# A change to a kernel

A Trainium2 kernel in raw Bass. Each change is traced through the code before it is run; then its result is given, and at the end why.

## The inputs

From the reference program:

~~~python
kernel_name = 'mk_pixart_resid_d2_seqx_r8_27b010'
~~~

The reference program's inputs, by name, type and shape:

~~~text
x: float32 [16, 128, 128]
ctx_1024: float32 [16, 128, 128]
condB_tau: float32 [16]
fside_BxS2_0: float32 [16, 128]
L0_xcond_Wq: float32 [128, 128]
L0_xcond_bq: float32 [128]
L0_xcond_Wk: float32 [128, 128]
L0_xcond_bk: float32 [128]
L0_xcond_Wv: float32 [128, 128]
L0_xcond_bv: float32 [128]
L0_xcond_Wo: float32 [128, 128]
L0_xcond_bo: float32 [128]
L0_ffn_Wg: float32 [128, 8]
L0_ffn_W1: float32 [8, 128, 512]
L0_ffn_b1: float32 [8, 512]
L0_ffn_W2: float32 [8, 512, 128]
L0_ffn_b2: float32 [8, 128]
L1_xcond_Wq: float32 [128, 128]
L1_xcond_bq: float32 [128]
L1_xcond_Wk: float32 [128, 128]
L1_xcond_bk: float32 [128]
L1_xcond_Wv: float32 [128, 128]
L1_xcond_bv: float32 [128]
L1_xcond_Wo: float32 [128, 128]
L1_xcond_bo: float32 [128]
L1_ffn_Wg: float32 [128, 8]
L1_ffn_bg: float32 [8]
L1_ffn_W1: float32 [8, 128, 512]
L1_ffn_b1: float32 [8, 512]
L1_ffn_W2: float32 [8, 512, 128]
L1_ffn_b2: float32 [8, 128]
~~~

## The kernel

This version passes the check below. Parts that the changes do not touch are left out, as marked.

~~~python
from contextlib import ExitStack
import numpy as np
import concourse.bass as bass
from concourse import mybir
F32 = mybir.dt.float32
F32R = mybir.dt.float32r
ALU = mybir.AluOpType
ACT = mybir.ActivationFunctionType
AX = mybir.AxisListType
P = 128
LAYERS = 2
BATCHES = 16
GROUP = 4
GROUPS = BATCHES // GROUP
GT = GROUP * P
TOKENS = BATCHES * P
HEADS = 16
HD = P // HEADS
HG = 4
HROWS = P // HG
UNITS = HG
EXPERTS = 8
FF = 512
FC = FF // P
LN_EPS = 1e-5
GATE_EPS = 1e-12
SOFTMAX_SCALE = 1.0 / float(np.sqrt(HD))
MISC_BANKS = 3
H_BANKS = 2
VW = 16
HW = 32
Y_BANKS = 2
ROW_ONE, ROW_MAX = 3 * HD, 3 * HD + 2
B1_ROWS = EXPERTS * FC
MISC = ("wT", "rT", "ctxT", "xT1", "qp", "kp", "vp", "qs", "ks", "mT", "pT", "oT", "wo", "xT2", "lg", "gT",
        "acc")
def attention_order(layer):
    def piece(g, *names):
        return [(n, layer, g) if isinstance(n, str) else (n[0], layer, g, n[1]) for n in names]
# ... lines 40 to 44 left out
    yield from piece(1, "ln1a")
    yield from piece(0, *[(k, j) for k in ("ks", "qs") for j in range(HG)])
    yield from piece(1, "ln1b")
    grouped = [("ln1a", -7, 0), ("ln1b", -7, 2), ("bo", -7, 2), ("xT1", -7, 3), ("kp", -5, 2), ("qp", -5, 3), ("vp", -3, 3)]
    grouped += [((k, j), at, j) for j in range(HG) for k, at in (("ks", -4), ("qs", -3))]
    grouped += [("ctxT", -5, 0)] if layer == 0 else []
    second = [("xT1", -2, 0), ("kp", -2, 3), ("qp", -1, 0), ("vp", 1, 3)]
    second += [(("ks", j), at, i) for j, (at, i) in enumerate(((-1, 1), (-1, 3), (0, 0), (0, 1)))]
    second += [(("qs", j), at, i) for j, (at, i) in enumerate(((0, 2), (0, 3), (1, 0), (1, 1)))]
    second += [("ctxT", -2, 2)] if layer == 0 else []
    singles = [(-2, 1, ("vp", layer, 0)), (-2, 2, ("bo", layer, 0)), (-1, 0, ("bo", layer, 1))]
    singles += [(0, 3, ("wT", 1, 0)), (2, 3, ("w0", 0, 0))] if layer == 0 else [(-1, 2, ("acc", layer - 1, GROUPS - 1))]
    done = [("ln2a", 6, 0), ("ln2b", 6, 2), ("xT2", 6, 3), ("lg", 7, 2), ("lg2", 8, 0), ("lg3", 8, 1), ("gT", 8, 3)]
    for s in range(-2, BATCHES + 2):
# ... lines 59 to 66 left out
        for name, at, i in second:
            if s == at:
                between[i] += piece(1, name)
        for at, i, single in singles:
            if s == at:
                between[i].append(single)
        for i in range(UNITS):
            if s + 2 < BATCHES:
                yield ("A", layer, s + 2, i)
            if 0 <= s < BATCHES and i:
                yield ("B", layer, s, i - 1)
            if i == 2 and 0 <= s + 1 < BATCHES:
                yield ("mT", layer, s + 1)
            if 1 <= s <= BATCHES:
                yield ("PV", layer, s - 1, i)
# ... lines 82 to 84 left out
ATTENTION = [list(attention_order(layer)) for layer in range(LAYERS)]
def slots_of(layer):
    last, g = EXPERTS // 2 - 1, GROUPS - 1
    slots = {(0, -1, 0): [("pT", layer, BATCHES - 1)], (0, -1, 1): [("oT", layer, BATCHES - 1)],
             (0, -1, 2): [("wo", layer, BATCHES - 1)], (0, -1, 3): [("ln2a", layer, g)]}
    for k, c, kind in ((0, 1, "ln2b"), (0, 3, "xT2"), (1, 0, "lg"), (1, 1, "lg2"), (1, 2, "lg3"), (1, 3, "gT")):
        slots[(0, k, c)] = [(kind, layer, g)]
    for k in range(GROUPS - 1):
        slots[(last, GROUPS + 1 + k, 3)] = [("acc", layer, k)]
    if layer + 1 < LAYERS:
        for k, c, kind in ((1, 0, "kp"), (1, 1, "vp"), (6, 0, "ln1a"), (6, 2, "ln1b"), (7, 0, "xT1"), (7, 1, "qp")):
# ... lines 96 to 99 left out
SLOTS = [slots_of(layer) for layer in range(LAYERS)]
IN_SLOTS = {piece for slots in SLOTS for pieces in slots.values() for piece in pieces}
ORDER = [[piece for piece in order if piece not in IN_SLOTS] for order in ATTENTION]
SEQUENCE = []
# ... lines 104 to 106 left out
MISC_USE = {piece: n for n, piece in enumerate(p for p in SEQUENCE if p[0] in MISC)}
def build(nc, gates_dram, x, ctx_in, tau, delta, wts, b1, bqk, bv, bo, wg, bg, w1, w2, b2, out):
    stack = ExitStack()
    with stack:
        def sb(name, shape, dt=F32):
            return stack.enter_context(nc.sbuf_tensor(name, shape, dt))
        def sem(name):
            return stack.enter_context(nc.semaphore(name))
        def f32(ap):
            return ap.bitcast(F32)
        X = sb("X", [P, BATCHES, P])
        ctx_raw = sb("ctx_raw", [P, BATCHES, P])
        ctx_hi, ctx_lo = sb("ctx_hi", [P, TOKENS], F32R), sb("ctx_lo", [P, TOKENS], F32R)
        xt_hi, xt_lo = sb("xt_hi", [P, TOKENS], F32R), sb("xt_lo", [P, TOKENS], F32R)
        w_hi, w_lo = sb("w_hi", [P, LAYERS, 4, P], F32R), sb("w_lo", [P, LAYERS, 4, P], F32R)
        cols = sb("cols", [P, P])
        B2_ROW = LAYERS * (B1_ROWS + 2)
        N_ROWS = B2_ROW + LAYERS * EXPERTS
        ident = sb("ident", [P, P])
# ... lines 126 to 142 left out
        part_hi, part_lo = sb("part_hi", [P, 2, GT], F32R), sb("part_lo", [P, 2, GT], F32R)
        big = sb("big", [P, 2, 2, HG, GT], F32R)
        k_apart = sb("k_apart", [P, 2, HG, HG, P], F32R)
        q2 = sb("q2", [P, 2, HG, P], F32R)
        probs = sb("probs", [P, 2, UNITS, HG, P])
        w_raw, rows_raw = probs[:, 0:LAYERS, 0, :, :], probs[:, 0, 1, 0, :]
        delta_raw, delta_sc = probs[0:BATCHES, 0, 1, 1, :], probs[0:BATCHES, 0, 1, 2, :]
        delta_hi, delta_lo = probs[0:BATCHES, 1, 1, 0, :], probs[0:BATCHES, 1, 1, 1, :]
        v_sb = sb("v_sb", [P, 2, GROUP, HEADS, VW])
# ... lines 152 to 161 left out
        before = cmp_ge
        rank = sb("rank", [P, GROUP, EXPERTS])
        gates = sb("gates", [P, GROUP, EXPERTS])
        gates_t = ctx_raw[0:EXPERTS, :, :].rearrange("p b d -> p (b d)")
        hidden = probs[:, 0, 0:2, :, :].rearrange("p s j l -> p s (j l)")
        gate_all = probs[:, 1, 0:2, :, :].rearrange("p s j l -> p s (j l)")
        weighted = sb("weighted", [P, 2, GT])
        def acc(g):
            return probs[:, g // 2, 2 + g % 2, :, :].rearrange("p j l -> p (j l)")
        w1_raw, w2_raw = sb("w1_raw", [P, 2, FF]), sb("w2_raw", [P, 2, FC, P])
        w1_hi, w1_lo = sb("w1_hi", [P, 2, FF], F32R), sb("w1_lo", [P, 2, FF], F32R)
        w2_hi, w2_lo = sb("w2_hi", [P, 2, FC, P], F32R), sb("w2_lo", [P, 2, FC, P], F32R)
        bank = [stack.enter_context(nc.psum_tensor(f"bank{n}", [P, 512], F32)) for n in range(8)]
        a_bank, b_bank, pv_bank, misc_bank = bank[0:2], bank[2:4], bank[4], bank[5:8]
        h_bank, y_bank = bank[0:2], bank[2:4]
# ... lines 177 to 179 left out
        in_ctx = [sem(f"in_ctx{g}") for g in range(GROUPS)]
# ... lines 181 to 190 left out
        full_ready, part_hi_ready, part_lo_ready = sem("full_ready"), sem("part_hi_ready"), sem("part_lo_ready")
        a_full, a_free, b_full, b_free = sem("a_full"), sem("a_free"), sem("b_full"), sem("b_free")
        k_apart_ready = [sem(f"k_apart_ready{n}") for n in range(2)]
        max_ready = sem("max_ready")
        pv_full, pv_free, attn_ready = sem("pv_full"), sem("pv_free"), sem("attn_ready")
        shifted_ready, exp_ready, gates_ready = sem("shifted_ready"), sem("exp_ready"), sem("gates_ready")
        compared, before_ready = sem("compared"), sem("before_ready")
        dve_step, act_step, pool_step = sem("dve_step"), sem("act_step"), sem("pool_step")
        w_load = [sem(f"w_load{s}") for s in range(2)]
        w_hi_ready = sem("w_hi_ready")
        w1_ready, w2_ready = sem("w1_ready"), sem("w2_ready")
        h_full, h_free = sem("h_full"), sem("h_free")
        hh_ready, hl_ready, pl_ready = sem("hh_ready"), sem("hl_ready"), sem("pl_ready")
        y_full, y_free = sem("y_full"), sem("y_free")
        gates_out = sem("gates_out")
        gate_all_ready = [sem(f"gate_all_ready{n}") for n in range(2)]
        weighted_ready, acc_ready = sem("weighted_ready"), sem("acc_ready")
        def hidden_part(part, slot):
            return big[:, slot, part, :, :]
        def q_tile(g):
            return big[:, g % 2, 0, :, :]
        def k_tile(g):
            return big[:, g % 2, 1, :, :]
        def misc(piece):
            n = MISC_USE[piece]
            return misc_bank[n % MISC_BANKS], n
        def wait_full(eng, n):
            eng.wait_ge(misc_full, n + 1)
        def wait_done(eng, piece):
            n = MISC_USE[piece]
            eng.wait_ge(misc_done[n % MISC_BANKS], n // MISC_BANKS + 1)
        def done(n):
            return misc_done[n % MISC_BANKS]
        UPL = BATCHES * UNITS
        HPL = EXPERTS * GROUPS * FC
        YPL = EXPERTS * GROUPS
        block = stack.enter_context(nc.Block())
        @block.sync
        def _(sp):
            def load_tokens(g):
                bs = slice(g * GROUP, (g + 1) * GROUP)
                sp.dma_start(X[:, bs, :], x[bs].rearrange("b t d -> t b d")).then_inc(in_x[g], 16)
                if g:
                    sp.dma_start(ctx_raw[:, bs, :], ctx_in[bs].rearrange("b t d -> t b d")).then_inc(in_ctx[g], 16)
            def load_weights(layer):
                for k in range(4):
                    sp.dma_start(w_raw[:, layer, k, :], wts[layer][k]).then_inc(in_w[layer], 16)
            load_tokens(0)
            sp.dma_start(delta_raw[:, :], delta).then_inc(in_delta, 16)
            sp.dma_start(tau_raw[:, :], tau.partition_broadcast(P)).then_inc(in_delta, 16)
            load_weights(0)
            load_tokens(1)
            def load_expert(layer, e, slot):
                sp.dma_start(w1_raw[:, slot, :], w1[layer][e]).then_inc(w_load[slot], 16)
                sp.dma_start(w2_raw[:, slot, :, :], w2[layer][e].rearrange("(c p) d -> p c d", p=P)).then_inc(w_load[slot], 16)
            sp.wait_ge(delta_ready, 1)
            sp.wait_ge(const_ready, ZERO_EXTRA)
            for i in range(HG):
                for k, src in enumerate((delta_hi[:, :], delta_lo[:, :])):
                    r = HROWS * i + ROW_ONE + k
                    sp.dma_start(f32(k_extra[r:r + 1, :]), src).then_inc(extra_ready, 16)
            for layer in range(LAYERS):
                sp.dma_start(bo_all[:, layer, :], bo[layer].partition_broadcast(P)).then_inc(in_small, 16)
                sp.dma_start(bv_all[:, layer, :], bv[layer].partition_broadcast(P)).then_inc(in_small, 16)
                sp.dma_start(wg_raw[:, layer, :], wg[layer]).then_inc(in_small, 16)
            sp.dma_start(bg_all[:, :], bg.partition_broadcast(P)).then_inc(in_small, 16)
            for layer in range(LAYERS):
                for b in range(BATCHES):
                    n = layer * BATCHES + b
                    if n == 0:
                        sp.wait_ge(const_ready, N_CONST)
                    if b % GROUP == 0:
                        for j in range(HG):
                            wait_done(sp, ("ks", layer, b // GROUP, j))
                    if n >= 2:
                        sp.wait_ge(a_full, (n - 1) * UNITS)
                    at = slice((b % GROUP) * P, (b % GROUP + 1) * P)
                    for i in range(HG):
                        rows = slice(HROWS * i, HROWS * (i + 1))
                        sp.dma_start(f32(k_apart[rows, n % 2, :, i, :]), f32(k_tile(b // GROUP)[rows, :, at]))\
                          .then_inc(k_apart_ready[n % 2], 16)
                    if n == 1:
                        load_weights(1)
                        for g in range(2, GROUPS):
                            load_tokens(g)
                        for slot in range(2):
                            load_expert(0, slot, slot)
                def store_gates(g):
                    wait_done(sp, ("gT", layer, g))
                    ts = slice(g * GT, (g + 1) * GT)
                    sp.dma_start(gates_dram[layer][:, ts], gates_t[:, ts]).then_inc(gates_out, 16)
                def spread_gates(it, slot, g):
                    u = slot * GROUPS + g
                    sp.wait_ge(y_free, it * (2 * GROUPS) + (layer * YPL + u + 1))
                    sp.dma_start(gate_all[:, u % 2, :],
                                 gates_dram[layer][it * 2 + slot, g * GT:(g + 1) * GT].partition_broadcast(P))\
                      .then_inc(gate_all_ready[u % 2], 16)
                def expert_pair(it):
                    for slot in range(2):
                        for g in range(GROUPS):
                            if isinstance(it, int) and it == 0 and slot == 0:
                                if g == GROUPS - 1:
                                    store_gates(g)
                                sp.wait_ge(gates_out, 16 * (layer * GROUPS + max(g + 1, GROUPS - 1)))
                            if g == 0:
                                last = isinstance(it, int) and it == EXPERTS // 2 - 1
                                if not last or layer + 1 < LAYERS:
                                    sp.wait_ge(w2_ready, it * 2 + (layer * EXPERTS + slot + 1))
                                    if last:
                                        load_expert(layer + 1, slot, slot)
                                    else:
                                        load_expert(layer, it * 2 + (2 + slot), slot)
                            spread_gates(it, slot, g)
                sp.wait_ge(pv_full, (layer + 1) * BATCHES)
                for g in range(GROUPS - 1):
                    store_gates(g)
                expert_pair(0)
                with sp.Fori(1, EXPERTS // 2 - 1) as it:
                    expert_pair(it)
                expert_pair(EXPERTS // 2 - 1)
            for g in range(GROUPS):
                wait_done(sp, ("acc", LAYERS - 1, g))
                bs = slice(g * GROUP, (g + 1) * GROUP)
                sp.dma_start(out[bs].rearrange("b t d -> t b d"), X[:, bs, :]).then_inc(out_done, 16)
            sp.wait_ge(out_done, 16 * GROUPS)
        @block.gpsimd
        def _(pool):
            pool.sem_inc(pl_ready, 1)
            pool.memset(ident[:, :], 0.0).then_inc(pool_step, 1)
            pool.wait_ge(pool_step, 1)
            pool.affine_select(out=ident[:, :], in_=ident[:, :], compare_op=ALU.not_equal, fill=1.0,
                               base=0, pattern=[[-1, P]], channel_multiplier=1).then_inc(ident_ready, 1)
            pool.memset(minus_half[:, :], -0.5)
            for sel in (sel_q_hi, sel_q_lo, sel_k_hi, sel_k_lo):
                pool.memset(f32(sel[:, :, :]), 0.0).then_inc(const_ready, 1)
            pool.memset(f32(k_extra[:, :]), 0.0).then_inc(const_ready, 1)
            def late_constants():
                pool.memset(lower[:, :, :], 1.0).then_inc(pool_step, 1)
                pool.wait_ge(pool_step, 2)
                pool.affine_select(out=lower[:, :, :], in_=lower[:, :, :], compare_op=ALU.is_gt, fill=0.0, base=0,
                                   pattern=[[1, EXPERTS], [-1, EXPERTS]], channel_multiplier=0).then_inc(const_ready, 1)
                pool.memset(f32(max_cols[:, :, :]), 0.0).then_inc(const_ready, 1)
                pool.memset(f32(k_apart[:, :, :, :, :]), 0.0).then_inc(const_ready, 1)
            steps = [2]
            def chained(ins):
                steps[0] += 1
                ins.then_inc(pool_step, 1)
                pool.wait_ge(pool_step, steps[0])
            def run(piece):
                layer = piece[1]
                kind, g = piece[0], piece[2]
                if kind in ("ln1a", "ln2a"):
                    if LN_INDEX[piece] == 0:
                        pool.wait_ge(const_ready, ZERO_EXTRA)
                    pool.wait_ge(var_ready, LN_INDEX[piece] + 1)
                    pool.tensor_tensor(rstd[:, :], var_eps[:, :], minus_half[:, :], ALU.pow).then_inc(rstd_ready, 1)
                    if LN_INDEX[piece] == 0:
                        late_constants()
                if kind == "bo":
                    pool.wait_ge(xn_ready, LN_INDEX[("ln1a", layer, g)] + 1)
                    if g == 0 and layer == 0:
                        pool.wait_ge(in_small, 16 * N_SMALL)
                    bs = slice(g * GROUP, (g + 1) * GROUP)
                    pool.tensor_tensor(X[:, bs, :], X[:, bs, :],
                                       bo_all[:, layer, :].unsqueeze(1).broadcast_to([P, GROUP, P]),
                                       ALU.add).then_inc(bo_added, 1)
                if kind == "lg":
                    pool.wait_ge(compared, layer * GROUPS + g + 1)
                    for t in range(GROUP):
                        ins = pool.tensor_tensor(cmp_low[:, t, :, :], cmp_ge[:, t, :, :], lower[:, :, :], ALU.mult)
                    chained(ins)
                    for t in range(GROUP):
                        ins = pool.tensor_tensor(before[:, t, :, :], lower[:, :, :].rearrange("p a c -> p c a"),
                                                 cmp_low[:, t, :, :].rearrange("p a c -> p c a"), ALU.subtract)
                    chained(ins)
                    pool.tensor_tensor(before[:, :, :, :], before[:, :, :, :], cmp_low[:, :, :, :],
                                       ALU.add).then_inc(before_ready, 1)
                if kind in ("kp", "qp"):
                    k = int(kind == "qp")
                    n = SPLIT_INDEX[piece]
                    if n >= 2:
                        last = ("qs" if k else "ks", *SPLITS[n - 2][1:], HG - 1)
                        wait_full(pool, MISC_USE[last])
                    pool.wait_ge(part_hi_ready, n + 1)
                    pool.tensor_tensor(part_lo[:, k, :], full[:, k, :], f32(part_hi[:, k, :]),
                                       ALU.subtract).then_inc(part_lo_ready, 1)
            def slot_pieces(it, k, c):
                if isinstance(it, int):
                    for piece in SLOTS[layer].get((it, k, c), ()):
                        run(piece)
            for layer in range(LAYERS):
                for piece in ORDER[layer]:
                    run(piece)
                pairs, per = EXPERTS // 2, 2 * GROUPS
                if layer:
                    wait_full(pool, MISC_USE[("acc", layer - 1, GROUPS - 1)])
                def split_odd(it, slot, g, c):
                    u = slot * GROUPS + g
                    pool.wait_ge(hh_ready, it * (per * FC) + (layer * HPL + u * FC + c + 1))
                    pool.tensor_tensor(hidden_part(1, u % 2)[:, c, :], hidden[:, c % 2, :],
                                       f32(hidden_part(0, u % 2)[:, c, :]), ALU.subtract).then_inc(pl_ready, 1)
                def accumulate(it, slot, g):
                    u = slot * GROUPS + g
                    pool.wait_ge(y_free, it * per + (layer * YPL + u + 1 + Y_BANKS))
                    pool.wait_ge(acc_ready, it * per + (layer * (YPL + 1) + u + 1))
                    pool.tensor_tensor(acc(g), acc(g), weighted[:, u % 2, :], ALU.add).then_inc(acc_ready, 1)
                def expert_pair(it):
                    units = [(it, slot, g) for slot in range(2) for g in range(GROUPS)]
                    follow = units[1:] + ([] if isinstance(it, int) and it == EXPERTS // 2 - 1 else [(it + 1, 0, 0)])
                    for k, unit in enumerate(units):
                        for c in range(FC):
                            if k < len(follow) and c % 2:
                                split_odd(*follow[k], c)
                            slot_pieces(it, k, c)
                        accumulate(*unit)
# ... lines 406 to 416 left out
        def _(pe):
            def claim(piece):
                b, n = misc(piece)
                if n >= MISC_BANKS:
                    pe.wait_ge(misc_done[n % MISC_BANKS], n // MISC_BANKS)
                return b
            def product(dst, hi, lo, rhi, rlo):
                pe.matmul(dst, hi, rhi, start=True, stop=False)
                pe.matmul(dst, hi, rlo, start=False, stop=False)
                return pe.matmul(dst, lo, rhi, start=False, stop=True)
            def tokens(b):
                return slice(b * P, (b + 1) * P)
            pe.wait_ge(ident_ready, 1)
            def run(piece):
# ... lines 431 to 440 left out
                elif kind == "rT":
                    pe.wait_ge(in_rows, 16 * 4 * LAYERS)
                    dst = claim(piece)
                    pe.transpose(dst[:, 0:N_ROWS], rows_raw[0:N_ROWS, :], ident[0:N_ROWS, 0:N_ROWS]).then_inc(misc_full, 1)
                elif kind == "ctxT":
                    pe.wait_ge(in_ctx[g], 16)
                    dst = claim(piece)
                    for t in range(GROUP):
                        last = pe.transpose(dst[:, tokens(t)], ctx_raw[:, g * GROUP + t, :], ident[:, :])
                    last.then_inc(misc_full, 1)
                elif kind in ("xT1", "xT2"):
                    pe.wait_ge(xn_ready, LN_INDEX[("ln" + kind[2] + "a", layer, g)] + 1)
# ... lines 453 to 513 left out
                elif kind == "B":
                    i = piece[3]
                    n = layer * UPL + b * UNITS + i
                    if i == 0:
                        wait_done(pe, ("mT", layer, b))
                    if n >= 2:
                        pe.wait_ge(b_free, n - 1)
                    rows = slice(HROWS * i, HROWS * (i + 1))
                    at = tokens(b % GROUP)
                    for j in range(HG):
                        last = pe.matmul(b_bank[n % 2][:, j * P:(j + 1) * P], k_tile(b // GROUP)[rows, j, at],
                                         q2[rows, b % 2, j, :], start=True, stop=True)
                    last.then_inc(b_full, 1)
                elif kind == "PV":
                    i = piece[3]
                    n = layer * UPL + b * UNITS + i
                    pe.wait_ge(b_free, n + 1)
                    if i == 0:
                        if b == 0 and layer == 0:
                            pe.wait_ge(sel_ready, 2)
                        if b % GROUP == 0:
                            wait_done(pe, ("vp", layer, b // GROUP))
                        pe.wait_ge(pv_free, layer * BATCHES + b)
                    for j in range(HG):
                        last = pe.matmul(pv_bank[HW * i:HW * i + VW, j * P:(j + 1) * P],
                                         v_sb[:, (b // GROUP) % 2, b % GROUP, HG * j + i, :],
                                         probs[:, b % 2, i, j, :], start=True, stop=True)
                    if i == UNITS - 1:
                        last.then_inc(pv_full, 1)
                elif kind == "pT":
# ... lines 544 to 577 left out
            def slot_pieces(it, k, c):
                if isinstance(it, int):
                    for piece in SLOTS[layer].get((it, k, c), ()):
                        run(piece)
            for layer in range(LAYERS):
# ... lines 583 to 589 left out
                def hidden_chunk(it, slot, g, c):
                    n = (slot * GROUPS + g) * FC + c
                    if g == 0 and c == 0:
                        pe.wait_ge(w1_ready, it * 2 + (layer * EXPERTS + slot + 1))
                    pe.wait_ge(h_free, it * (2 * GROUPS * FC) + (layer * HPL + n + 1))
                    dst = h_bank[c % H_BANKS][:, :]
                    cs, ts = slice(c * P, (c + 1) * P), slice(g * GT, (g + 1) * GT)
                    product(dst, w1_hi[:, slot, cs], w1_lo[:, slot, cs], xt_hi[:, ts], xt_lo[:, ts]).then_inc(h_full, 1)
                def output_part(it, slot, g, c):
                    u = slot * GROUPS + g
                    if g == 0 and c == 0:
                        pe.wait_ge(w2_ready, it * 2 + (layer * EXPERTS + slot + 1))
                    if c == 0:
                        pe.wait_ge(y_free, it * (2 * GROUPS) + (layer * YPL + u + 1))
                    ready = (hl_ready, pl_ready)[c % 2]
                    pe.wait_ge(ready, it * (GROUPS * FC) + (layer * HPL // 2 + (u * FC + c) // 2 + 2))
                    dst = y_bank[u % 2][:, :]
                    hi, lo = hidden_part(0, u % 2)[:, c, :], hidden_part(1, u % 2)[:, c, :]
                    pe.matmul(dst, w2_hi[:, slot, c, :], hi, start=(c == 0), stop=False)
                    pe.matmul(dst, w2_lo[:, slot, c, :], hi, start=False, stop=False)
                    last = pe.matmul(dst, w2_hi[:, slot, c, :], lo, start=False, stop=(c == FC - 1))
                    if c == FC - 1:
                        last.then_inc(y_full, 1)
                def expert_pair(it):
                    units = [(it, slot, g) for slot in range(2) for g in range(GROUPS)]
                    follow = units[1:] + ([] if isinstance(it, int) and it == EXPERTS // 2 - 1 else [(it + 1, 0, 0)])
                    for k, unit in enumerate(units):
                        for c in range(FC):
                            if k < len(follow):
                                hidden_chunk(*follow[k], c)
                            output_part(*unit, c)
                            slot_pieces(it, k, c)
# ... lines 622 to 631 left out
        def _(act):
# ... lines 633 to 647 left out
            def hi_part(piece):
                src, n = misc(piece)
                wait_full(act, n)
                dst = hi_target[piece[0]](piece)
                act.activation(dst, src[:, 0:dst.shape[1]], ACT.Copy).then_inc(hi_ready, 1)
            def split_weights(k, slot):
                raw, hi = ((w1_raw, w1_hi), (w2_raw, w2_hi))[k]
                src, dst = raw[:, slot], hi[:, slot]
                if k:
                    src, dst = (a.rearrange("p c d -> p (c d)") for a in (src, dst))
                act.activation(dst, src, ACT.Copy).then_inc(w_hi_ready, 1)
            def run(piece):
                layer = piece[1]
# ... lines 661 to 679 left out
                elif kind == "ks":
# ... lines 681 to 684 left out
                    act.activation(k_tile(g)[:, piece[3], :], src[:, :], ACT.Identity,
                                   bias=one_cols[:, 1:2]).then_inc(done(n), 1)
                elif kind == "mT":
                    src, n = misc(piece)
                    wait_full(act, n)
                    act.activation(q2[:, b % 2, :, :].rearrange("p j l -> p (j l)"), src[:, :],
                                   ACT.Copy).then_inc(done(n), 1)
                elif kind == "qs":
                    src, n = misc(piece)
# ... lines 694 to 696 left out
                    act.activation(q_tile(g)[:, piece[3], :], src[:, :], ACT.Identity,
                                   bias=one_cols[:, 0:1]).then_inc(done(n), 1)
                elif kind == "B":
                    i = piece[3]
# ... lines 701 to 706 left out
                elif kind == "PV" and piece[3] == UNITS - 1:
                    act.wait_ge(pv_full, layer * BATCHES + b + 1)
                    if layer * BATCHES + b >= 1:
                        lb = layer * BATCHES + b - 1
                        wait_full(act, MISC_USE[("pT", lb // BATCHES, lb % BATCHES)])
                    act.activation(heads_t[:, :], pv_bank[:, :], ACT.Copy).then_inc(pv_free, 1)
                elif kind == "lg":
                    act.wait_ge(shifted_ready, layer * GROUPS + g + 1)
                    act.activation(expd[:, :, :], shifted[:, :, :], ACT.Exp).then_inc(exp_ready, 1)
                elif kind == "gT":
                    src, n = misc(piece)
                    wait_full(act, n)
                    act.activation(gates_t[:, g * GT:(g + 1) * GT], src[0:EXPERTS, :], ACT.Copy).then_inc(done(n), 1)
            def slot_pieces(it, k, c):
                if isinstance(it, int):
                    for piece in SLOTS[layer].get((it, k, c), ()):
                        run(piece)
# ... lines 724 to 727 left out
                def expert_pair(it):
                    per = 2 * GROUPS
                    last_pair = isinstance(it, int) and it == EXPERTS // 2 - 1
                    for slot in range(2):
                        for g in range(GROUPS):
                            u = slot * GROUPS + g
                            if g >= 2 and not (slot and last_pair and layer + 1 == LAYERS):
                                loads = (layer * EXPERTS // 2 + slot + 1) * 32
                                act.wait_ge(w_load[1 - slot], it * 32 + loads)
                                act.wait_ge(y_full, it * per + (layer * YPL + slot * GROUPS + 1))
                                split_weights(g - 2, 1 - slot)
                            for c in range(FC):
                                n = u * FC + c
                                act.wait_ge(h_full, it * (per * FC) + (layer * HPL + n + 1))
                                act.wait_ge((hl_ready, pl_ready)[c % 2],
                                            it * (per * FC // 2) + ((layer * HPL + n) // 2 + 1))
                                act.sem_inc(act_step, 1)
                                col = it * (2 * FC) + (layer * B1_ROWS + slot * FC + c)
                                act.activation(hidden[:, c % 2, :], h_bank[c % H_BANKS][:, :], func,
                                               bias=cols[:, bass.ds(col, 1)]).then_inc(h_free, 1)
                                slot_pieces(it, u - 1, c)
                    if last_pair:
                        for c in range(FC):
                            slot_pieces(it, per - 1, c)
# ... lines 752 to 758 left out
            def chained(ins):
                steps[0] += 1
                ins.then_inc(dve_step, 1)
                dve.wait_ge(dve_step, steps[0])
# ... lines 763 to 770 left out
            def lo_part(piece):
                src, n = misc(piece)
                hi, lo = split_target[piece[0]](piece)
                hi_count[0] += 1
                dve.wait_ge(hi_ready, hi_count[0])
                dve.tensor_tensor(lo, src[:, 0:hi.shape[1]], f32(hi), ALU.subtract).then_inc(done(n), 1)
# ... lines 777 to 794 left out
            def other_constants():
                dve.memset(v_sb[:, :, :, :, :], 0.0).then_inc(dve_step, 1)
                steps[0] += 1
                dve.wait_ge(in_small, 16 * N_SMALL)
                chained(dve.tensor_copy(wg_hi[:, :, :], wg_raw[:, :, :]))
                dve.tensor_tensor(wg_lo[:, :, :], wg_raw[:, :, :], f32(wg_hi[:, :, :]), ALU.subtract)
                dve.memset(v_sb[:, :, :, :, HD:HD + 1], 1.0)
                dve.memset(pv_bank[:, :], 0.0).then_inc(sel_ready, 1)
                dve.wait_ge(const_ready, N_CONST)
            def split_weights(k, slot):
                raw, hi, lo, ready = ((w1_raw, w1_hi, w1_lo, w1_ready), (w2_raw, w2_hi, w2_lo, w2_ready))[k]
                dve.tensor_tensor(lo[:, slot], raw[:, slot], f32(hi[:, slot]), ALU.subtract).then_inc(ready, 1)
            top, total, rtotal, picked, guarded, rpicked = (gsmall[:, k, :] for k in range(6))
            def over_experts(a):
                return a.unsqueeze(2).broadcast_to([P, GROUP, EXPERTS])
# ... lines 810 to 951 left out
            def slot_pieces(it, k, c):
                if isinstance(it, int):
                    for piece in SLOTS[layer].get((it, k, c), ()):
                        run(piece)
# ... lines 956 to 959 left out
                def split_hidden(it, slot, g, c):
                    u = slot * GROUPS + g
                    n = layer * HPL + u * FC + c
                    dve.wait_ge(h_free, it * (per * FC) + (n + 1 + H_BANKS))
                    dve.tensor_copy(hidden_part(0, u % 2)[:, c, :], hidden[:, c % 2, :]).then_inc(hh_ready, 1)
                    if c % 2 == 0:
                        dve.wait_ge(hh_ready, it * (per * FC) + (n + 1))
                        dve.tensor_tensor(hidden_part(1, u % 2)[:, c, :], hidden[:, c % 2, :],
                                          f32(hidden_part(0, u % 2)[:, c, :]), ALU.subtract).then_inc(hl_ready, 1)
                def weigh_output(it, slot, g):
                    u = slot * GROUPS + g
                    dve.wait_ge(y_full, it * per + (layer * YPL + u + 1))
                    dve.wait_ge(gate_all_ready[u % 2], it * (16 * GROUPS) + 16 * (layer * YPL // 2 + u // 2 + 1))
                    dve.wait_ge(acc_ready, it * per + (layer * (YPL + 1) + u + 0))
                    column = cols[:, bass.ds(it * 2 + (B2_ROW + layer * EXPERTS + slot), 1)]
                    dve.scalar_tensor_tensor(out=weighted[:, u % 2, :], in0=y_bank[u % 2][:, :], scalar=column,
                                             in1=gate_all[:, u % 2, :], op0=ALU.add, op1=ALU.mult).then_inc(y_free, 1)
                def expert_pair(it):
                    units = [(it, slot, g) for slot in range(2) for g in range(GROUPS)]
                    follow = units[1:] + ([] if isinstance(it, int) and it == EXPERTS // 2 - 1 else [(it + 1, 0, 0)])
                    for k, unit in enumerate(units):
                        for c in range(FC):
                            if k < len(follow):
                                split_hidden(*follow[k], c)
                            slot_pieces(it, k, c)
                        weigh_output(*unit)
                        if k % GROUPS in (1, 2) and not (k >= GROUPS and len(follow) < len(units) and layer + 1 == LAYERS):
                            matrix, ahead = k % GROUPS - 1, k // GROUPS
                            dve.wait_ge(w_hi_ready, it * 4 + (layer * 2 * EXPERTS + 3 + 2 * ahead + matrix))
                            split_weights(matrix, 1 - ahead)
# ... lines 990 to 998 left out
LNS = [p for p in SEQUENCE if p[0] in ("ln1a", "ln2a")]
LN_INDEX = {p: n for n, p in enumerate(LNS)}
SPLITS = [p for p in SEQUENCE if p[0] in ("kp", "qp")]
SPLIT_INDEX = {p: n for n, p in enumerate(SPLITS)}
N_SMALL = 3 * LAYERS + 1
ZERO_SEL = 4
ZERO_EXTRA = ZERO_SEL + 1
N_CONST = ZERO_EXTRA + 3
def kernel(**inputs):
# ... lines 1008 to 1011 left out
    for name, value in inputs.items():
        a = np.ascontiguousarray(value)
        arrays[f"in_{name}"] = a
        aps[name] = nc.dram_tensor(f"in_{name}", a.shape, mybir.dt.from_np(a.dtype), kind="ExternalInput").ap()
    out = nc.dram_tensor("out_x", (BATCHES, P, P), F32, kind="ExternalOutput").ap()
    def both(part, names):
        return [[aps[f"L{layer}_{part}_{n}"] for n in names] for layer in range(LAYERS)]
    def each(name):
        return [aps[f"L{layer}_{name}"] for layer in range(LAYERS)]
    gates_dram = [nc.dram_tensor(f"gates{layer}", (EXPERTS, TOKENS), F32).ap() for layer in range(LAYERS)]
# ... lines 1022 to 1028 left out
~~~

## The check

Each version is built for the chip and then run in the instruction-level simulator with its race detector on. The run must end, and the outputs must be finite and agree with the reference within bounds. A version can fail by a data race, a semaphore race, a deadlock, NaN or inf, wrong values, a read of memory that it has not written, or a refusal by the build. The simulator fills memory that was never written with NaN and refuses most reads of bytes that still belong to an earlier tile.

## Change 1, to the kernel above

~~~diff
--- before.py
+++ after.py
@@ -45,6 +45,7 @@
     yield from piece(1, "ln1a")
     yield from piece(0, *[(k, j) for k in ("ks", "qs") for j in range(HG)])
     yield from piece(1, "ln1b")
+    yield ("vp", layer, 0)
     grouped = [("ln1a", -7, 0), ("ln1b", -7, 2), ("bo", -7, 2), ("xT1", -7, 3), ("kp", -5, 2), ("qp", -5, 3), ("vp", -3, 3)]
     grouped += [((k, j), at, j) for j in range(HG) for k, at in (("ks", -4), ("qs", -3))]
     grouped += [("ctxT", -5, 0)] if layer == 0 else []
@@ -52,7 +53,7 @@
     second += [(("ks", j), at, i) for j, (at, i) in enumerate(((-1, 1), (-1, 3), (0, 0), (0, 1)))]
     second += [(("qs", j), at, i) for j, (at, i) in enumerate(((0, 2), (0, 3), (1, 0), (1, 1)))]
     second += [("ctxT", -2, 2)] if layer == 0 else []
-    singles = [(-2, 1, ("vp", layer, 0)), (-2, 2, ("bo", layer, 0)), (-1, 0, ("bo", layer, 1))]
+    singles = [(-2, 2, ("bo", layer, 0)), (-1, 0, ("bo", layer, 1))]
     singles += [(0, 3, ("wT", 1, 0)), (2, 3, ("w0", 0, 0))] if layer == 0 else [(-1, 2, ("acc", layer - 1, GROUPS - 1))]
     done = [("ln2a", 6, 0), ("ln2b", 6, 2), ("xT2", 6, 3), ("lg", 7, 2), ("lg2", 8, 0), ("lg3", 8, 1), ("gT", 8, 3)]
     for s in range(-2, BATCHES + 2):
@@ -75,7 +76,7 @@
                 yield ("A", layer, s + 2, i)
             if 0 <= s < BATCHES and i:
                 yield ("B", layer, s, i - 1)
-            if i == 2 and 0 <= s + 1 < BATCHES:
+            if i == 1 and 0 <= s + 1 < BATCHES:
                 yield ("mT", layer, s + 1)
             if 1 <= s <= BATCHES:
                 yield ("PV", layer, s - 1, i)
@@ -87,7 +88,7 @@
     last, g = EXPERTS // 2 - 1, GROUPS - 1
     slots = {(0, -1, 0): [("pT", layer, BATCHES - 1)], (0, -1, 1): [("oT", layer, BATCHES - 1)],
              (0, -1, 2): [("wo", layer, BATCHES - 1)], (0, -1, 3): [("ln2a", layer, g)]}
-    for k, c, kind in ((0, 1, "ln2b"), (0, 3, "xT2"), (1, 0, "lg"), (1, 1, "lg2"), (1, 2, "lg3"), (1, 3, "gT")):
+    for k, c, kind in ((0, 1, "ln2b"), (0, 3, "xT2"), (1, 0, "lg"), (1, 1, "lg2"), (1, 2, "lg3"), (2, 1, "gT")):
         slots[(0, k, c)] = [(kind, layer, g)]
     for k in range(GROUPS - 1):
         slots[(last, GROUPS + 1 + k, 3)] = [("acc", layer, k)]
@@ -115,7 +116,7 @@
         def f32(ap):
             return ap.bitcast(F32)
         X = sb("X", [P, BATCHES, P])
-        ctx_raw = sb("ctx_raw", [P, BATCHES, P])
+        ctx_raw = sb("ctx_raw", [P, 2 * GROUP, P])
         ctx_hi, ctx_lo = sb("ctx_hi", [P, TOKENS], F32R), sb("ctx_lo", [P, TOKENS], F32R)
         xt_hi, xt_lo = sb("xt_hi", [P, TOKENS], F32R), sb("xt_lo", [P, TOKENS], F32R)
         w_hi, w_lo = sb("w_hi", [P, LAYERS, 4, P], F32R), sb("w_lo", [P, LAYERS, 4, P], F32R)
@@ -143,7 +144,7 @@
         part_hi, part_lo = sb("part_hi", [P, 2, GT], F32R), sb("part_lo", [P, 2, GT], F32R)
         big = sb("big", [P, 2, 2, HG, GT], F32R)
         k_apart = sb("k_apart", [P, 2, HG, HG, P], F32R)
-        q2 = sb("q2", [P, 2, HG, P], F32R)
+        q2 = sb("q2", [P, HG, P], F32R)
         probs = sb("probs", [P, 2, UNITS, HG, P])
         w_raw, rows_raw = probs[:, 0:LAYERS, 0, :, :], probs[:, 0, 1, 0, :]
         delta_raw, delta_sc = probs[0:BATCHES, 0, 1, 1, :], probs[0:BATCHES, 0, 1, 2, :]
@@ -168,9 +169,11 @@
         weighted = sb("weighted", [P, 2, GT])
         def acc(g):
             return probs[:, g // 2, 2 + g % 2, :, :].rearrange("p j l -> p (j l)")
-        w1_raw, w2_raw = sb("w1_raw", [P, 2, FF]), sb("w2_raw", [P, 2, FC, P])
-        w1_hi, w1_lo = sb("w1_hi", [P, 2, FF], F32R), sb("w1_lo", [P, 2, FF], F32R)
-        w2_hi, w2_lo = sb("w2_hi", [P, 2, FC, P], F32R), sb("w2_lo", [P, 2, FC, P], F32R)
+        w1_raw, w2_raw = sb("w1_raw", [P, 2, FF]), sb("w2_raw", [P, 2, FF])
+        split_tiles = sb("split_tiles", [P, 2, 4, FF], F32R)
+        q_apart_odd = sb("q_apart_odd", [P, HG, HG * P], F32R)
+        w1_hi, w1_lo, w2_hi, w2_lo = (split_tiles[:, :, k, :] for k in range(4))
+        q_apart = (split_tiles[:, 1, :, :], q_apart_odd[:, :, :])
         bank = [stack.enter_context(nc.psum_tensor(f"bank{n}", [P, 512], F32)) for n in range(8)]
         a_bank, b_bank, pv_bank, misc_bank = bank[0:2], bank[2:4], bank[4], bank[5:8]
         h_bank, y_bank = bank[0:2], bank[2:4]
@@ -191,6 +194,8 @@
         full_ready, part_hi_ready, part_lo_ready = sem("full_ready"), sem("part_hi_ready"), sem("part_lo_ready")
         a_full, a_free, b_full, b_free = sem("a_full"), sem("a_free"), sem("b_full"), sem("b_free")
         k_apart_ready = [sem(f"k_apart_ready{n}") for n in range(2)]
+        q_apart_ready = [sem(f"q_apart_ready{n}") for n in range(2)]
+        q_zeros_ready = sem("q_zeros_ready")
         max_ready = sem("max_ready")
         pv_full, pv_free, attn_ready = sem("pv_full"), sem("pv_free"), sem("attn_ready")
         shifted_ready, exp_ready, gates_ready = sem("shifted_ready"), sem("exp_ready"), sem("gates_ready")
@@ -231,7 +236,9 @@
                 bs = slice(g * GROUP, (g + 1) * GROUP)
                 sp.dma_start(X[:, bs, :], x[bs].rearrange("b t d -> t b d")).then_inc(in_x[g], 16)
                 if g:
-                    sp.dma_start(ctx_raw[:, bs, :], ctx_in[bs].rearrange("b t d -> t b d")).then_inc(in_ctx[g], 16)
+                    if g >= 2:
+                        wait_full(sp, MISC_USE[("ctxT", 0, g - 2)])
+                    sp.dma_start(ctx_raw[:, (g % 2) * GROUP:(g % 2 + 1) * GROUP, :], ctx_in[bs].rearrange("b t d -> t b d")).then_inc(in_ctx[g], 16)
             def load_weights(layer):
                 for k in range(4):
                     sp.dma_start(w_raw[:, layer, k, :], wts[layer][k]).then_inc(in_w[layer], 16)
@@ -242,7 +249,8 @@
             load_tokens(1)
             def load_expert(layer, e, slot):
                 sp.dma_start(w1_raw[:, slot, :], w1[layer][e]).then_inc(w_load[slot], 16)
-                sp.dma_start(w2_raw[:, slot, :, :], w2[layer][e].rearrange("(c p) d -> p c d", p=P)).then_inc(w_load[slot], 16)
+                sp.dma_start(w2_raw[:, slot, :].rearrange("p (c d) -> p c d", c=FC),
+                             w2[layer][e].rearrange("(c p) d -> p c d", p=P)).then_inc(w_load[slot], 16)
             sp.wait_ge(delta_ready, 1)
             sp.wait_ge(const_ready, ZERO_EXTRA)
             for i in range(HG):
@@ -255,7 +263,7 @@
                 sp.dma_start(wg_raw[:, layer, :], wg[layer]).then_inc(in_small, 16)
             sp.dma_start(bg_all[:, :], bg.partition_broadcast(P)).then_inc(in_small, 16)
             for layer in range(LAYERS):
-                for b in range(BATCHES):
+                def spread_k(b):
                     n = layer * BATCHES + b
                     if n == 0:
                         sp.wait_ge(const_ready, N_CONST)
@@ -269,16 +277,37 @@
                         rows = slice(HROWS * i, HROWS * (i + 1))
                         sp.dma_start(f32(k_apart[rows, n % 2, :, i, :]), f32(k_tile(b // GROUP)[rows, :, at]))\
                           .then_inc(k_apart_ready[n % 2], 16)
-                    if n == 1:
-                        load_weights(1)
-                        for g in range(2, GROUPS):
-                            load_tokens(g)
-                        for slot in range(2):
-                            load_expert(0, slot, slot)
+                def spread_q(b):
+                    n = layer * BATCHES + b
+                    wait_done(sp, ("mT", layer, b))
+                    if b == 0:
+                        sp.wait_ge(q_zeros_ready, 2 * layer + 2)
+                    if n >= 2:
+                        sp.wait_ge(b_full, (n - 1) * UNITS)
+                    for i in range(HG):
+                        rows = slice(HROWS * i, HROWS * (i + 1))
+                        sp.dma_start(f32(q_apart[n % 2][rows, :, i * P:(i + 1) * P]), f32(q2[rows, :, :]))\
+                          .then_inc(q_apart_ready[n % 2], 16)
                 def store_gates(g):
                     wait_done(sp, ("gT", layer, g))
-                    ts = slice(g * GT, (g + 1) * GT)
-                    sp.dma_start(gates_dram[layer][:, ts], gates_t[:, ts]).then_inc(gates_out, 16)
+                    if layer or g:
+                        sp.wait_ge(gates_out, 16 * (layer * GROUPS + g))
+                    sp.dma_start(gates_dram[layer][:, g * GT:(g + 1) * GT], gates_t[:, (g % 2) * GT:(g % 2 + 1) * GT]).then_inc(gates_out, 16)
+                spread_k(0)
+                spread_k(1)
+                if layer == 0:
+                    load_weights(1)
+                    for g in range(2, GROUPS):
+                        load_tokens(g)
+                    load_expert(0, 0, 0)
+                for b in range(BATCHES):
+                    if b + 2 < BATCHES:
+                        spread_k(b + 2)
+                    spread_q(b)
+                    if b >= 2 * GROUP + 1 and b % GROUP == 1:
+                        store_gates((b - 2 * GROUP - 1) // GROUP)
+                sp.wait_ge(b_full, (layer + 1) * UPL)
+                load_expert(layer, 1, 1)
                 def spread_gates(it, slot, g):
                     u = slot * GROUPS + g
                     sp.wait_ge(y_free, it * (2 * GROUPS) + (layer * YPL + u + 1))
@@ -294,7 +323,7 @@
                                 sp.wait_ge(gates_out, 16 * (layer * GROUPS + max(g + 1, GROUPS - 1)))
                             if g == 0:
                                 last = isinstance(it, int) and it == EXPERTS // 2 - 1
-                                if not last or layer + 1 < LAYERS:
+                                if not last or (layer + 1 < LAYERS and slot == 0):
                                     sp.wait_ge(w2_ready, it * 2 + (layer * EXPERTS + slot + 1))
                                     if last:
                                         load_expert(layer + 1, slot, slot)
@@ -302,8 +331,7 @@
                                         load_expert(layer, it * 2 + (2 + slot), slot)
                             spread_gates(it, slot, g)
                 sp.wait_ge(pv_full, (layer + 1) * BATCHES)
-                for g in range(GROUPS - 1):
-                    store_gates(g)
+                store_gates(GROUPS - 2)
                 expert_pair(0)
                 with sp.Fori(1, EXPERTS // 2 - 1) as it:
                     expert_pair(it)
@@ -324,6 +352,9 @@
             for sel in (sel_q_hi, sel_q_lo, sel_k_hi, sel_k_lo):
                 pool.memset(f32(sel[:, :, :]), 0.0).then_inc(const_ready, 1)
             pool.memset(f32(k_extra[:, :]), 0.0).then_inc(const_ready, 1)
+            def clear_q_apart():
+                for tiles in q_apart:
+                    pool.memset(f32(tiles), 0.0).then_inc(q_zeros_ready, 1)
             def late_constants():
                 pool.memset(lower[:, :, :], 1.0).then_inc(pool_step, 1)
                 pool.wait_ge(pool_step, 2)
@@ -331,6 +362,7 @@
                                    pattern=[[1, EXPERTS], [-1, EXPERTS]], channel_multiplier=0).then_inc(const_ready, 1)
                 pool.memset(f32(max_cols[:, :, :]), 0.0).then_inc(const_ready, 1)
                 pool.memset(f32(k_apart[:, :, :, :, :]), 0.0).then_inc(const_ready, 1)
+                clear_q_apart()
             steps = [2]
             def chained(ins):
                 steps[0] += 1
@@ -379,6 +411,10 @@
                     for piece in SLOTS[layer].get((it, k, c), ()):
                         run(piece)
             for layer in range(LAYERS):
+                if layer:
+                    pool.wait_ge(y_full, layer * YPL)
+                    pool.wait_ge(w2_ready, layer * EXPERTS)
+                    clear_q_apart()
                 for piece in ORDER[layer]:
                     run(piece)
                 pairs, per = EXPERTS // 2, 2 * GROUPS
@@ -446,7 +482,7 @@
                     pe.wait_ge(in_ctx[g], 16)
                     dst = claim(piece)
                     for t in range(GROUP):
-                        last = pe.transpose(dst[:, tokens(t)], ctx_raw[:, g * GROUP + t, :], ident[:, :])
+                        last = pe.transpose(dst[:, tokens(t)], ctx_raw[:, (g % 2) * GROUP + t, :], ident[:, :])
                     last.then_inc(misc_full, 1)
                 elif kind in ("xT1", "xT2"):
                     pe.wait_ge(xn_ready, LN_INDEX[("ln" + kind[2] + "a", layer, g)] + 1)
@@ -515,15 +551,12 @@
                     i = piece[3]
                     n = layer * UPL + b * UNITS + i
                     if i == 0:
-                        wait_done(pe, ("mT", layer, b))
+                        m = layer * BATCHES + b
+                        pe.wait_ge(q_apart_ready[m % 2], 16 * HG * (m // 2 + 1))
                     if n >= 2:
                         pe.wait_ge(b_free, n - 1)
-                    rows = slice(HROWS * i, HROWS * (i + 1))
-                    at = tokens(b % GROUP)
-                    for j in range(HG):
-                        last = pe.matmul(b_bank[n % 2][:, j * P:(j + 1) * P], k_tile(b // GROUP)[rows, j, at],
-                                         q2[rows, b % 2, j, :], start=True, stop=True)
-                    last.then_inc(b_full, 1)
+                    pe.matmul(b_bank[n % 2][:, :], k_tile(b // GROUP)[:, i, tokens(b % GROUP)],
+                              q_apart[(layer * BATCHES + b) % 2][:, i, :], start=True, stop=True).then_inc(b_full, 1)
                 elif kind == "PV":
                     i = piece[3]
                     n = layer * UPL + b * UNITS + i
@@ -534,10 +567,10 @@
                         if b % GROUP == 0:
                             wait_done(pe, ("vp", layer, b // GROUP))
                         pe.wait_ge(pv_free, layer * BATCHES + b)
-                    for j in range(HG):
-                        last = pe.matmul(pv_bank[HW * i:HW * i + VW, j * P:(j + 1) * P],
-                                         v_sb[:, (b // GROUP) % 2, b % GROUP, HG * j + i, :],
-                                         probs[:, b % 2, i, j, :], start=True, stop=True)
+                    for k in range(HG):
+                        last = pe.matmul(pv_bank[HW * k:HW * k + VW, i * P:(i + 1) * P],
+                                         v_sb[:, (b // GROUP) % 2, b % GROUP, HG * i + k, :],
+                                         probs[:, b % 2, i, k, :], start=True, stop=True)
                     if i == UNITS - 1:
                         last.then_inc(pv_full, 1)
                 elif kind == "pT":
@@ -605,9 +638,9 @@
                     pe.wait_ge(ready, it * (GROUPS * FC) + (layer * HPL // 2 + (u * FC + c) // 2 + 2))
                     dst = y_bank[u % 2][:, :]
                     hi, lo = hidden_part(0, u % 2)[:, c, :], hidden_part(1, u % 2)[:, c, :]
-                    pe.matmul(dst, w2_hi[:, slot, c, :], hi, start=(c == 0), stop=False)
-                    pe.matmul(dst, w2_lo[:, slot, c, :], hi, start=False, stop=False)
-                    last = pe.matmul(dst, w2_hi[:, slot, c, :], lo, start=False, stop=(c == FC - 1))
+                    pe.matmul(dst, w2_hi[:, slot, c * P:(c + 1) * P], hi, start=(c == 0), stop=False)
+                    pe.matmul(dst, w2_lo[:, slot, c * P:(c + 1) * P], hi, start=False, stop=False)
+                    last = pe.matmul(dst, w2_hi[:, slot, c * P:(c + 1) * P], lo, start=False, stop=(c == FC - 1))
                     if c == FC - 1:
                         last.then_inc(y_full, 1)
                 def expert_pair(it):
@@ -653,8 +686,6 @@
             def split_weights(k, slot):
                 raw, hi = ((w1_raw, w1_hi), (w2_raw, w2_hi))[k]
                 src, dst = raw[:, slot], hi[:, slot]
-                if k:
-                    src, dst = (a.rearrange("p c d -> p (c d)") for a in (src, dst))
                 act.activation(dst, src, ACT.Copy).then_inc(w_hi_ready, 1)
             def run(piece):
                 layer = piece[1]
@@ -687,7 +718,10 @@
                 elif kind == "mT":
                     src, n = misc(piece)
                     wait_full(act, n)
-                    act.activation(q2[:, b % 2, :, :].rearrange("p j l -> p (j l)"), src[:, :],
+                    n_batch = layer * BATCHES + b
+                    if n_batch:
+                        act.wait_ge(q_apart_ready[(n_batch - 1) % 2], 16 * HG * ((n_batch - 1) // 2 + 1))
+                    act.activation(q2[:, :, :].rearrange("p j l -> p (j l)"), src[:, :],
                                    ACT.Copy).then_inc(done(n), 1)
                 elif kind == "qs":
                     src, n = misc(piece)
@@ -716,7 +750,9 @@
                 elif kind == "gT":
                     src, n = misc(piece)
                     wait_full(act, n)
-                    act.activation(gates_t[:, g * GT:(g + 1) * GT], src[0:EXPERTS, :], ACT.Copy).then_inc(done(n), 1)
+                    if layer * GROUPS + g >= 2:
+                        act.wait_ge(gates_out, 16 * (layer * GROUPS + g - 1))
+                    act.activation(gates_t[:, (g % 2) * GT:(g % 2 + 1) * GT], src[0:EXPERTS, :], ACT.Copy).then_inc(done(n), 1)
             def slot_pieces(it, k, c):
                 if isinstance(it, int):
                     for piece in SLOTS[layer].get((it, k, c), ()):
~~~

### Trace

1. Hunks in order.
 - `vp(layer,0)` moves from step -2 to the preamble. `mT(s+1)` moves from i=2 to i=1. `gT` of group 3 moves from slot (0,1,3) to (0,2,1).
 - `ctx_raw`, and with it `gates_t`, shrinks to 8 batches (1024 columns). `q2` loses its double buffer.
 - `split_tiles` [P,2,4,FF] holds the four weight tiles. `q_apart` is (slot 1 of `split_tiles`, `q_apart_odd`). `w2_raw` is flattened. New semaphores are `q_apart_ready[2]` and `q_zeros_ready`.
 - SP: ctx loads wait on ctxT; `spread_k`, `spread_q` and rotating `store_gates`; expert 1 of each layer is loaded after all B.
 - Pool: `clear_q_apart` runs in each layer. PE: ctxT index, B as one matmul, PV re-indexed, flat w2 slices. ACT: flat split, waits in mT and gT.

2. Early `vp`. Layer 0 has ctxT and kp of group 0 in the same preamble. `vp` must follow the zeroing in `other_constants`; the call site and the vp handler are left out, so that order is not shown. All compute engines walk one sequence, so numbering stays consistent. For layer 1, `slots_of` names "vp" for the next layer; its key is left out.

3. Does mT at i=1 come before its inputs? mT(s+1) uses the results of A(s+1,0..3), yielded at step s-1. At s=-1, i=1, mT(0) follows A(0,*) of step -2. For batch 4, the qs pieces of group 1 end at s=1 and mT(4) is at s=3. All inputs are earlier.

4. Context ring. `load_tokens(2)` waits for ctxT 0 and `load_tokens(3)` for ctxT 1, in the order s=-2, i=2. To reach that, PE needs A(0,*), hence `spread_k(0)`, which SP issues before the loads. `in_ctx[1]` comes from `load_tokens(1)`, earlier still. No cycle. PE reads `(g % 2) * GROUP + t` after `in_ctx[g]`.

5. Can gates overwrite context still needed? Taking a group's offset as 4g, as the printed "second" and "done" tables suggest, ctxT 3 is at 12-5=7 and gT 0 at step 8. ACT waits misc_full for gT 0, which PE raises after ctxT 2 and 3. Both halves are then free.

6. Gates ring. gT g=2 waits gates_out >= 16 (store 0); g=3 waits 32 (store 1); layer 1 g=0 waits 48 (layer 0 store 2, same half); g=1 waits 64. `store_gates` first waits 16*(layer*4+g), so stores are serial and 16 cannot be made from mixed increments. Stores 0 and 1 are issued at b=9 and b=13. Store 0 follows `spread_q(9)`, needing mT(9) at s=8, i=1, and then gT 0 at s=8, i=3. PE gets there with `spread_k(10)` and `spread_q(8)`, both issued at b=8. Store 1 is alike at s=12. Store 2 follows pv_full; gT 2 at s=16 needs only store 0.

7. gT 3 at (0,2,1): SP stores it before `spread_gates(0,0,3)`, which `weigh_output` at k=3 needs. ACT reaches it at u=3, c=1, PE at k=2, c=1. Both precede the k=3 output, and nothing there needs gate 3. Closed.

8. The q loop. `spread_q(n)` waits mT(n) done, zeros, and b_full >= (n-1)*4, meaning B through batch n-2, the last reader of the same tile. n=2: 4; n=15: 56; n=16: 60, batch 14. PE waits 64*(m//2+1): four DMAs of 16 per spread, so m=0:64, m=2:128, m=31:1024. The full count is awaited.

9. Single `q2`: ACT at mT(n) waits the full count of spread n-1. Could this be a cycle? ACT mT(s+1) at step s needs `spread_q(s)`, which needs mT(s) (step s-1) and B(s-2); B(s,0) needs the same spread. Before it SP runs `spread_k(s+2)`, needing A(s) complete, yielded at s-2, and for s+2=4 the ks pieces, last at s=0. A(s+2,0) at the start of step s needs `spread_k(s+2)`, queued after `spread_q(s-1)`, whose mT(s-1) is at step s-2. No cycle. The next increment on the same semaphore, spread n+1, waits for mT(n+1), behind ACT's wait. No semaphore race.

10. B arithmetic. Before, unit i, column j used `k_tile[rows_i, j]` and `q2[rows_i, j]`. Now unit i, column block k gives k_tile[:, i].T times q_apart[:, i, kP:(k+1)P], non-zero only in rows_k, equal to q2[rows_k, i]. So `probs[:, b%2, i, k]` is head 4i+k. PV uses `HG * i + k`, partitions 32k, columns iP: before, head HG*j+i sat at partitions 32i, columns jP. Identical placement. k_tile is written on all 128 partitions by ks, so zero times a finite value holds. Output is 512 fp32, one bank.

11. PV writes four quadrants per unit with start=True and stop=True. By the Trainium skill's PSUM page the start clears bits, not data, so the columns of earlier units survive. pv_free is still awaited at i=0 and pv_full rises after unit 3. PV i reads only probs unit i, covered by b_free n+1.

12. Zeros. Pool clears both tiles at the end of `late_constants`: count 2. Layer 1 clears after y_full >= 32 and w2_ready >= 8, so PE has finished the slot 1 weights and DVE has written the last lo; ACT's hi precede DVE. SP waits 4 before layer 1's first spread. The DMAs always write the same diagonal blocks, so off-diagonal zeros persist. Odd-tile readers (batch 15) are behind y_full 32 on PE.

13. Does `split_tiles` slot 1 see weights too early? ACT's printed splits of slot 1 wait w_load[1]: layer 0 pair 0 waits 32, layer 1 waits 160. SP issues `load_expert(layer, 1, 1)` after b_full >= 64*(layer+1). DVE's first in-loop wait is w_hi_ready >= 3, so the two earlier hi parts belong to slot 0. Loads on slot 1 total 4 per layer: experts 1, 3, 5, 7. The removed last-pair slot 1 load took a wait w2_ready >= 8 with it. SP in layer 1 has passed q_zeros_ready 4, behind Pool's w2_ready 8, so the raw buffers are free.

14. Shapes: w1_hi = split_tiles[:, :, 0, :] is [P,2,512]; `c * P` slices give 128 columns; the `w2_raw` DMA view is (c d), same bytes. q_apart writes bitcast float32r to float32 on both sides, so there is no cast on an SP DMA. Pool touches SBUF only.

15. Space: -4096 (ctx_raw), -2048 (q2), +8192 (q_apart_odd), weight tiles equal: +2048 bytes per partition. Printed tensors sum to about 175 KB; the declarations in lines 126 to 142 are left out, so no total can be formed, but the growth is small.

16. Weighing: no deciding line fails. The riskiest new access is the weight write into slot 1 over q_apart, closed by `sp.wait_ge(b_full, (layer + 1) * UPL)` before the load, and its return to zeros, closed by Pool's y_full and w2_ready waits. Remaining doubt lies in the hidden vp handler and the space total. The forecast is a pass.

Verdict before the run: it passes the check (chance of passing: 84 in 100).

### Result

The version passed the check.

## Why change 1 passed

A near version failed with a semaphore race:

~~~text
SemaphoreRace: Activation (I-6530) waits for semaphore $164 gates_out >= 16, which can be met by SP (I-221) (incremented it to 16) and also by SP (I-271) (incremented it to 32): on hardware the wait may pass after either.
~~~

From that version to this one:

~~~diff
--- before.py
+++ after.py
@@ -291,4 +291,6 @@
                 def store_gates(g):
                     wait_done(sp, ("gT", layer, g))
+                    if layer or g:
+                        sp.wait_ge(gates_out, 16 * (layer * GROUPS + g))
                     sp.dma_start(gates_dram[layer][:, g * GT:(g + 1) * GT], gates_t[:, (g % 2) * GT:(g % 2 + 1) * GT]).then_inc(gates_out, 16)
                 spread_k(0)
~~~

The gates now rotate through two halves of `gates_t`, so ACT may write group 2 only after store 0 has read its half. ACT asks for this with `act.wait_ge(gates_out, 16 * (layer * GROUPS + g - 1))`, which is 16 for group 2. All stores raise the one semaphore `gates_out`.

The line that keeps the count meaningful is in `store_gates`: `sp.wait_ge(gates_out, 16 * (layer * GROUPS + g))`. Store 1 is issued only at 16, store 2 only at 32, and the first store of layer 1 only at 64. A count of 16 can then come from store 0 alone.

The near version lacks exactly this wait. There `wait_done(sp, ("gT", layer, g))` orders store 1 after its own gates, but SP does not wait for store 0's count on `gates_out` before it issues store 1. The message names that: ACT's wait for 16 can be met by SP I-221, which took it to 16, or by I-271, which took it to 32; these are likely stores 0 and 1.

The rule is in the message, and the Trainium skill's DMA page agrees: a DMA's increment arrives as separate engine completions, and two DMAs in flight on one semaphore can fill each other's count. ACT's wait for 16 then does not by itself show that store 0 has read its half. Harm on a chip was not run.

The trace in hindsight. The forecast was right. Step 6 decided it: it recounted ACT's waits as 16, 32, 48 and 64 and noted that serial stores leave no mixed increments, which is the near version's fault. Steps 8 and 9 close the same question for `q_apart_ready`, and steps 12 and 13 the reuse of slot 1 of `split_tiles`. Step 5 inferred the offset of 4 per group, since the lines that apply it are left out; step 2 left the zeroing of `v_sb` before the early `vp` open; step 15 could form no full space total, though its printed sum recounts to 175360 bytes. The pass settles these doubts for the build and the simulator only.

To carry over. When a buffer that DMAs store from becomes a ring and its reuse is gated by a threshold on one shared DMA semaphore, check that each store that a wait does not count is issued only after that wait has passed or after the full count of the stores it counts has arrived, not merely after its own data is ready.
